# A change to a kernel

A Trainium2 kernel in raw Bass. Each change is traced through the code before it is run; then its result is given, and at the end why.

## The inputs

From the reference program:

~~~python
kernel_name = 'mk_cond_seq_d2_seqx_r4_29a394'
~~~

The reference program's inputs, by name, type and shape:

~~~text
x: float32 [16, 256, 256]
cond_2048: float32 [16, 512]
mask_BxSx1_fk1: float32 [16, 256, 1]
mask_BxS_ik0: int32 [16, 256]
L0_cond_ln_w: float32 [256]
L0_cond_ln_b: float32 [256]
L0_cond_Wq: float32 [256, 256]
L0_cond_bq: float32 [256]
L0_cond_Wk: float32 [256, 256]
L0_cond_bk: float32 [256]
L0_cond_Wv: float32 [256, 256]
L0_cond_bv: float32 [256]
L0_cond_W_emb: float32 [512, 512]
L0_cond_b_emb: float32 [512]
L0_cond_ln2_w: float32 [256]
L0_cond_ln2_b: float32 [256]
L0_cond_W_out: float32 [256, 256]
L0_cond_b_out: float32 [256]
L1_cond_norm_scale: float32 [256]
L1_cond_norm_bias: float32 [256]
L1_cond_Wq: float32 [256, 256]
L1_cond_bq: float32 [256]
L1_cond_Wk: float32 [256, 256]
L1_cond_bk: float32 [256]
L1_cond_Wv: float32 [256, 256]
L1_cond_bv: float32 [256]
L1_cond_film_emb_W: float32 [512, 512]
L1_cond_film_emb_b: float32 [512]
L1_cond_film_norm_scale: float32 [256]
L1_cond_film_norm_bias: float32 [256]
L1_cond_film_out_W: float32 [256, 256]
L1_cond_film_out_b: float32 [256]
~~~

## The kernel

This version passes the check below. Parts that the changes do not touch are left out, as marked.

~~~python
from contextlib import ExitStack
import concourse.bass as bass
from concourse import mybir
P = 128
ACT = mybir.ActivationFunctionType
ALU = mybir.AluOpType
F32 = mybir.dt.float32
F16 = mybir.dt.float16
I32 = mybir.dt.int32
AX_X = mybir.AxisListType.X
EPS = 1e-5
Z_SCALE = 256.0
W_SCALE = 64.0
G_SCALE = 64.0
QKV_SCALE = Z_SCALE * W_SCALE
OUT_SCALE = G_SCALE * W_SCALE * 2.0
MASK0 = 1.0e6
MASK1 = 1.0e30
BIG = 3.0e38
class Step:
    def __init__(self, base, front, layer=None):
        self.base, self.front, self.layer = base, front, layer
        self.static = layer is None
# ... lines 24 to 26 left out
        self.index = step.base + k
        self.parity = k % 2
        self.static = step.static
        self.exists = not step.static or 0 <= k < sequences * layers
        self.layer = k // sequences if step.static else step.layer
        self.sequence = self.index - self.layer * sequences
# ... lines 33 to 36 left out
def two_layers(nc, x, cond_t, mask0_row, mask1_row, mask0_col, mask1_col, identity, indicators,
               columns, rows, w_in, w_emb, w_out, out):
    B, S, D = x.shape
    L = w_in.shape[0]
    TE = w_emb.shape[1]
    T, C, EC = S // P, D // P, TE // P
    DH = (32, 16)
    HEADS = [D // d for d in DH]
    HC = [P // d for d in DH]
    N = T * D
    LAST = B * L
    assert T == 2 and C == 2 and L == 2 and B % 2 == 0
    x_dram = x.rearrange("b (t p) f -> p b t f", p=P)
    out_dram = out.rearrange("b (t p) f -> p b t f", p=P)
    mask_dram = nc.dram_tensor("mask_rows", (L, B, S), F32, kind="Internal").ap()
    ctx = ExitStack()
    with ctx:
        def sb(name, shape, dt=F32):
            return ctx.enter_context(nc.sbuf_tensor(name, shape, dt))
        def pair(name, shape, dt=F32):
            return [sb(f"{name}{i}", shape, dt) for i in range(2)]
        def bank(name):
            return ctx.enter_context(nc.psum_tensor(name, [P, 512], F32))
        def sem(name):
            return ctx.enter_context(nc.semaphore(name))
        x_all = sb("x_all", [P, B * N])
# ... lines 63 to 65 left out
        col = sb("col", [P, L * 18])
        w_raw = [sb(f"w_raw{l}", [P, C * 3 * D]) for l in range(L)]
        wo_raw = [sb(f"wo_raw{l}", [P, C * D]) for l in range(L)]
        bo = 2 * D
        wemb = [sb(f"wemb{l}", [P, EC * 2 * D]) for l in range(L)]
        row_b = [sb(f"row_b{l}", [P, 3 * D]) for l in range(L)]
        w_hi = [sb(f"w_hi{l}", [P, C * 3 * D], F16) for l in range(L)]
        w_lo = [sb(f"w_lo{l}", [P, C * 3 * D], F16) for l in range(L)]
        lnw = [sb(f"lnw{l}", [P, C]) for l in range(L)]
        wo_hi = [sb(f"wo_hi{l}", [P, C * D], F16) for l in range(L)]
        wo_lo = [sb(f"wo_lo{l}", [P, C * D], F16) for l in range(L)]
        ln_b = [sb(f"ln_b{l}", [P, C * P]) for l in range(L)]
        ck = [sb(f"ck{l}", [P, C]) for l in range(L)]
        bias_hi_lo = [sb(f"bias_hi_lo{l}", [P, 2 * D], F16) for l in range(L)]
        bias_row, bias_tmp = sb("bias_row", [64, 2 * D]), sb("bias_tmp", [64, 2 * D])
        sel_q = sb("sel_q", [P, P], F16)
        cond = sb("cond", [P, EC * B])
        cond_s = sb("cond_s", [P, EC * B])
        cond_t2 = sb("cond_t2", [P, EC * B])
        film = sb("film", [P, 4 * B])
# ... lines 86 to 88 left out
        m0r = sb("m0r", [B, S])
        m1r = sb("m1r", [B, S], I32)
        m_add = [sb(f"m_add{l}", [B, S]) for l in range(L)]
        neg_half = sb("neg_half", [P, T])
        x_stats, x_mv, x_rstd = pair("x_stats", [P, T * 6]), pair("x_mv", [P, T * 2]), pair("x_rstd", [P, T])
        x_ve, y_ve, x_nm, x_shift = (pair(n, [P, T]) for n in ("x_ve", "y_ve", "x_nm", "x_shift"))
        z, z_hi, z_lo = pair("z", [P, N]), pair("z_hi", [P, N], F16), pair("z_lo", [P, N], F16)
        m_row, k_add = pair("m_row", [P, S]), pair("k_add", [P, C * S])
# ... lines 97 to 114 left out
        ps_att = bank("ps_att")
        ps_y = [bank(f"ps_y{t}") for t in range(T)]
        const_in, cond_in, col_in, mask_in = map(sem, ("const_in", "cond_in", "col_in", "mask_in"))
        w_in_s = [sem(f"w_in{l}") for l in range(L)]
        w_late_in = [sem(f"w_late_in{l}") for l in range(L)]
        x_in = [sem(f"x_in{i}") for i in range(2)]
        m_row_in = [sem(f"m_row_in{i}") for i in range(2)]
        mask_rows_made, mask_rows_out = sem("mask_rows_made"), sem("mask_rows_out")
        ln_b_ready, lnw_ready, w_hi_made, w_ready = map(sem, ("ln_b_ready", "lnw_ready", "w_hi_made", "w_ready"))
        wo_hi_made, wo_ready = map(sem, ("wo_hi_made", "wo_ready"))
        rows_done, rows_made, rows_scaled, rows_split = map(sem, ("rows_done", "rows_made", "rows_scaled", "rows_split"))
        rows_ready, ck_done, ck_made, ck_ready = map(sem, ("rows_ready", "ck_done", "ck_made", "ck_ready"))
        film_done, film_made, film_mixed, item_col_ready = map(
            sem, ("film_done", "film_made", "film_mixed", "item_col_ready"))
        cond_tanh, cond_silu, vmask_made = map(sem, ("cond_tanh", "cond_silu", "vmask_made"))
        neg_half_made, sel_cleared, sel_made, ind_made, block_mask_made = map(
            sem, ("neg_half_made", "sel_cleared", "sel_made", "ind_made", "block_mask_made"))
        x_bn, x_stats_ready, x_powered, x_shift_ready, z_ready = map(
            sem, ("x_bn", "x_stats_ready", "x_powered", "x_shift_ready", "z_ready"))
# ... lines 134 to 138 left out
        k_rsum_ready, att_done, att_s_ready, att_t_done, att_t_ready = map(
            sem, ("k_rsum_ready", "att_done", "att_s_ready", "att_t_done", "att_t_ready"))
# ... lines 141 to 146 left out
        x_plus_ready, o_done, x_new, out_out = map(sem, ("x_plus_ready", "o_done", "x_new", "out_out"))
# ... lines 148 to 155 left out
        def steps(engine, run):
            for front in range(0, 6):
                run(Step(0, front))
            with engine.Fori(6, B - 1, 2) as r:
                for u in range(2):
                    run(Step(r, u, 0))
            for front in range(B, B + 6):
                run(Step(0, front))
            with engine.Fori(B + 6, LAST - 1, 2) as r:
                for u in range(2):
                    run(Step(r, u, 1))
            for front in range(LAST, LAST + 4):
                run(Step(0, front))
        def at(step, back):
            return Item(step, back, B, L)
        def part(tile, i, width=D):
            return tile[:, i * width:(i + 1) * width]
        @block.sync
        def _(sp):
            sp.dma_start(col[:, :], columns).then_inc(col_in, 16)
            sp.dma_start(w_raw[0][:, :].rearrange("p (c n) -> p c n", c=C),
                         w_in[0].rearrange("(c p) n -> p c n", p=P)).then_inc(w_in_s[0], 16)
            sp.dma_start(m0r[:, :], mask0_row).then_inc(mask_in, 16)
            sp.dma_start(m1r[:, :], mask1_row).then_inc(mask_in, 16)
            sp.dma_start(row_b[0][:, :], rows[0].partition_broadcast(P)).then_inc(w_in_s[0], 16)
            sp.wait_ge(mask_rows_made, L)
            for l in range(L):
                sp.dma_start(mask_dram[l], m_add[l][:, :]).then_inc(mask_rows_out, 16)
            sp.wait_ge(mask_rows_out, 16 * L)
            def step(s):
                m, done = at(s, 0), at(s, 4)
                if m.exists:
                    j, p = m.index, m.parity
                    if not m.first_two:
                        sp.wait_ge(k_add_ready, j - 1)
                    row = mask_dram[m.layer, m.sequence] if m.static else mask_dram[m.layer, bass.ds(m.sequence, 1), :].rearrange("a n -> (a n)")
                    sp.dma_start(m_row[p][:, :], row.partition_broadcast(P)).then_inc(m_row_in[p], 16)
                if s.static and s.front == 2:
                    with sp.Fori(2, B - 1, 2) as b:
                        for u in range(2):
                            sp.wait_ge(x_in[u], 8 * b)
                            sp.dma_start(x_all[:, bass.ds((b + u) * N, N)].rearrange("p (a t f) -> p a t f", a=1, t=T),
                                         x_dram[:, bass.ds(b + u, 1)]).then_inc(x_in[u], 16)
                if done.exists and done.layer == 1:
                    sp.wait_ge(x_new, done.index + 1)
                    sp.dma_start(out_dram[:, bass.ds(done.sequence, 1)],
                                 x_all[:, bass.ds(done.sequence * N, N)].rearrange("p (a t f) -> p a t f", a=1, t=T))\
                      .then_inc(out_out, 16)
            steps(sp, step)
            sp.wait_ge(out_out, 16 * B)
        @block.scalar
        def _(act):
# ... lines 208 to 211 left out
            act.dma_start(cond[:, :], cond_t).then_inc(cond_in, 16)
            act.dma_start(m0c[:, :], mask0_col).then_inc(cond_in, 16)
            act.dma_start(m1c[:, :], mask1_col).then_inc(cond_in, 16)
            for l in range(L):
                if l:
                    act.dma_start(w_raw[l][:, :].rearrange("p (c n) -> p c n", c=C),
                                  w_in[l].rearrange("(c p) n -> p c n", p=P)).then_inc(w_in_s[l], 16)
                    act.dma_start(row_b[l][:, :], rows[l].partition_broadcast(P)).then_inc(w_in_s[l], 16)
                act.dma_start(wo_raw[l][:, :].rearrange("p (c n) -> p c n", c=C),
                              w_out[l].rearrange("(c p) n -> p c n", p=P)).then_inc(w_late_in[l], 16)
                act.dma_start(wemb[l][:, :].rearrange("p (c n) -> p c n", c=EC),
                              w_emb[l].rearrange("(c p) n -> p c n", p=P)).then_inc(w_late_in[l], 16)
            def cond_half_tanh():
                act.wait_ge(cond_in, 48)
                nc.scalar.activation(cond_t2[:, :], cond[:, :], ACT.Tanh, scale=0.5).then_inc(cond_tanh, 1)
            def weights_high(l):
                W = 3 * D
                act.wait_ge(lnw_ready, l + 1)
                act.wait_ge(w_in_s[l], 32)
                for c in range(C):
                    last = nc.scalar.activation(part(w_hi[l], c, W), part(w_raw[l], c, W), ACT.Copy,
                                                scale=lnw[l][:, c:c + 1])
                last.then_inc(w_hi_made, 1)
            def out_weights_high(l):
                act.wait_ge(w_late_in[l], 32)
                nc.scalar.activation(wo_hi[l][:, :], wo_raw[l][:, :], ACT.Copy, scale=W_SCALE).then_inc(wo_hi_made, 1)
# ... lines 238 to 243 left out
            def exps_turned(a):
                j, p = a.index, a.parity
                act.wait_ge(eqt_done, j + 1)
                if not a.first_two:
                    act.wait_ge(y_done, j - 1)
                nc.scalar.activation(eq_t[p][:, :], ps_qy[:, :], ACT.Copy).then_inc(eq_t_ready, 1)
                act.wait_ge(ekr_done, j + 1)
                nc.scalar.activation(ek_row[p][:, :], ps_eo[:, :], ACT.Copy).then_inc(ek_row_ready, 1)
# ... lines 252 to 261 left out
            def exp_q(a):
                j, p = a.index, a.parity
                act.wait_ge(q_sub_ready, T * j + T)
                if not a.first_two:
                    act.wait_ge(eqt_done, j - 1)
                nc.scalar.activation(eq[p][:, :], q_sub[p][:, :], ACT.Exp, scale=1.0 / QKV_SCALE).then_inc(eq_ready, 1)
# ... lines 268 to 300 left out
            def v_masked(a, t):
                j, p = a.index, a.parity
                act.wait_ge(q_sub_ready, T * j + t + 1)
                if t == 0:
                    act.wait_ge(vcol_ready, j + 1)
                    if not a.first_two:
                        act.wait_ge(att_done, j - 1)
                nc.scalar.activation(part(v[p], t), ps_qv[t][:, D:2 * D], ACT.Copy, scale=vcol[p][:, t:t + 1])\
                  .then_inc(v_ready, 1)
            weights_high(0)
            def step(s):
                f, tz, pr, aa, o = (at(s, back) for back in range(5))
                if s.static and s.front == 2:
                    cond_half_tanh()
                    out_weights_high(0)
                if s.static and s.front == 4:
                    weights_high(1)
                if s.static and s.front == 5:
                    out_weights_high(1)
                if aa.exists:
                    exps_turned(aa)
                if tz.exists:
                    z_high(tz)
                if o.exists:
                    condition(o)
                if aa.exists and aa.layer == 1:
                    att_turned(aa)
                if o.exists:
                    g_high(o)
                if pr.exists:
                    v_masked(pr, 0)
                    exp_k(pr)
                if f.exists:
                    normalise(f)
                if pr.exists:
                    exp_q(pr)
                    v_masked(pr, 1)
            steps(act, step)
        @block.gpsimd
        def _(pool):
            pool.wait_ge(neg_half_made, 1)
            def indicators_in_place():
                pool.wait_ge(const_in, 32)
                first = 0
                for l in range(L):
                    for p in range(2):
                        for c in range(C):
                            base = c * (P + HC[l]) + P
                            last = pool.tensor_copy(att_e[l][p][:, base:base + HC[l]], head_ind[:, first:first + HC[l]])
                    first += HC[l]
                last.then_inc(ind_made, 1)
# ... lines 352 to 374 left out
            def v_columns(a):
                j, p = a.index, a.parity
                if a.starts_layer and a.layer == 0:
                    pool.wait_ge(vmask_made, 1)
                if not a.first_two:
                    pool.wait_ge(v_ready, T * (j - 1))
                first = a.sequence * 6 + 2 * C
                pool.tensor_copy(vcol[p][:, :], item_col[a.layer][:, bass.ds(first, T)]).then_inc(vcol_ready, 1)
# ... lines 383 to 400 left out
            def add_out_bias(a):
                j, p = a.index, a.parity
                if a.starts_layer:
                    pool.wait_ge(w_in_s[a.layer], 32)
                if a.layer == 0:
                    pool.wait_ge(x_in[p], 8 * (j - p) + 16)
                else:
                    pool.wait_ge(x_new, j - B + 1)
                if not a.first_two:
                    pool.wait_ge(x_new, j - 1)
                pool.tensor_tensor(x_plus[p][:, :].rearrange("p (t f) -> p t f", t=T),
# ... lines 412 to 414 left out
            def step(s):
                f, tz, o = at(s, 0), at(s, 1), at(s, 4)
                if o.exists:
                    y_normalise(o)
                    ab_columns(o)
                if f.exists:
                    x_scale(f)
                if o.exists:
                    add_out_bias(o)
                if f.exists:
                    k_addend(f)
                if tz.exists:
                    v_columns(tz)
                if s.static and s.front == 1:
                    indicators_in_place()
            steps(pool, step)
        @block.vector
        def _(dve):
            vec = nc.vector
            def constants():
                vec.memset(neg_half[:, :], -0.5).then_inc(neg_half_made, 1)
                for l in range(L):
                    vec.memset(bias_hi_lo[l][:, :], 0.0)
                vec.memset(sel_q[:, :], 0.0).then_inc(sel_cleared, 1)
                dve.wait_ge(sel_cleared, 1)
                for r in (0, 32):
                    last = vec.memset(sel_q[r:r + 1, :], Z_SCALE)
                last.then_inc(sel_made, 1)
            def mask_rows():
                dve.wait_ge(mask_in, 32)
                vec.tensor_scalar(m_add[0][:, :], m0r[:, :], -1.0, MASK0 * QKV_SCALE, ALU.add, ALU.mult)\
                   .then_inc(mask_rows_made, 1)
                vec.tensor_scalar(m_add[1][:, :], m1r[:, :], 1.0, -MASK1, ALU.is_equal, ALU.mult)\
                   .then_inc(mask_rows_made, 1)
            def block_masks():
                dve.wait_ge(const_in, 32)
                first = 0
                for l in range(L):
                    last = vec.tensor_copy(block_mask[l][:, :].rearrange("p (h d) -> p h d", d=DH[l]),
                                           head_ind[:, first:first + HC[l]].unsqueeze(2).to_broadcast([P, HC[l], DH[l]]))
                    first += HC[l]
                last.then_inc(block_mask_made, 1)
            def value_masks():
                dve.wait_ge(cond_in, 48)
                for t in range(T):
                    it = [item_col[l][:, :].rearrange("p (b k) -> p k b", k=6)[:, 2 * C + t, :] for l in range(L)]
                    vec.tensor_scalar(it[0], m0c[:, t * B:(t + 1) * B], 1.0 / QKV_SCALE, None, ALU.mult)
                    last = vec.tensor_scalar(it[1], m1c[:, t * B:(t + 1) * B], 1.0, 1.0 / QKV_SCALE,
                                             ALU.not_equal, ALU.mult)
                last.then_inc(vmask_made, 1)
            def ln_bias(l):
                dve.wait_ge(col_in, 16)
                for c in range(C):
                    b = col[:, 18 * l + 2 + c:18 * l + 3 + c]
                    last = vec.tensor_copy(ln_b[l][:, c * P:(c + 1) * P], b.to_broadcast([P, P]))
                last.then_inc(ln_b_ready, 1)
            def weight_scale(l):
                vec.tensor_scalar(lnw[l][:, :], col[:, 18 * l:18 * l + C], W_SCALE, None, ALU.mult).then_inc(lnw_ready, 1)
            def layer_weights(l):
                W = 3 * D
                dve.wait_ge(w_hi_made, l + 1)
                for c in range(C):
                    last = vec.scalar_tensor_tensor(part(w_lo[l], c, W), part(w_raw[l], c, W), lnw[l][:, c:c + 1],
                                                    part(w_hi[l], c, W), ALU.mult, ALU.subtract)
                last.then_inc(w_ready, 1)
            def out_weights(l):
                dve.wait_ge(wo_hi_made, l + 1)
                vec.scalar_tensor_tensor(wo_lo[l][:, :], wo_raw[l][:, :], W_SCALE, wo_hi[l][:, :],
                                         ALU.mult, ALU.subtract).then_inc(wo_ready, 1)
            def k_bias(l, bank):
                dve.wait_ge(ck_done, l + 1)
                vec.tensor_tensor(ck[l][:, :], bank[:, 0:C], col[:, 18 * l + 4:18 * l + 6], ALU.add).then_inc(ck_made, 1)
                dve.wait_ge(ck_made, l + 1)
                vec.tensor_scalar(ck[l][:, :], ck[l][:, :], QKV_SCALE, None, ALU.mult).then_inc(ck_ready, 1)
            def row_biases(l, bank):
                dve.wait_ge(rows_done, l + 1)
                if l:
                    dve.wait_ge(rows_ready, l)
                vec.tensor_tensor(bias_row[:, 0:2 * D], bank[0:64, :], row_b[l][0:64, 0:2 * D], ALU.add)\
                   .then_inc(rows_made, 1)
                dve.wait_ge(rows_made, l + 1)
                vec.tensor_scalar(bias_tmp[:, :], bias_row[:, :], W_SCALE, None, ALU.mult).then_inc(rows_scaled, 1)
                dve.wait_ge(rows_scaled, l + 1)
                vec.tensor_copy(bias_hi_lo[l][0:64, :], bias_tmp[:, :]).then_inc(rows_split, 1)
                dve.wait_ge(rows_split, l + 1)
                vec.tensor_tensor(bias_hi_lo[l][32:64, :], bias_tmp[32:64, :], bias_hi_lo[l][32:64, :],
                                  ALU.subtract).then_inc(rows_ready, 1)
            def silu_cond():
                dve.wait_ge(cond_tanh, 1)
                vec.scalar_tensor_tensor(cond_s[:, :], cond_t2[:, :], 1.0, cond[:, :], ALU.add, ALU.mult)\
                   .then_inc(cond_silu, 1)
            def film_columns(l, bank, first):
                base = 18 * l
                dve.wait_ge(film_done, l + 1)
                if l:
                    dve.wait_ge(item_col_ready, l)
                for e in range(2 * C):
                    last = vec.tensor_scalar(film[:, e * B:(e + 1) * B], bank[:, first + e * B:first + (e + 1) * B], 0.5,
                                             col[:, base + 6 + e:base + 7 + e], ALU.mult, ALU.add)
                last.then_inc(film_made, 1)
                dve.wait_ge(film_made, l + 1)
                it = item_col[l][:, :].rearrange("p (b k) -> p k b", k=6)
                for c in range(C):
                    l2w, l2b = col[:, base + 10 + c:base + 11 + c], col[:, base + 12 + c:base + 13 + c]
                    vec.tensor_scalar(it[:, 2 * c, :], film[:, c * B:(c + 1) * B], 1.0, l2w, ALU.add, ALU.mult)
                    last = vec.tensor_scalar(it[:, 2 * c + 1, :], film[:, c * B:(c + 1) * B], 1.0, l2b, ALU.add, ALU.mult)
                last.then_inc(film_mixed, 1)
                dve.wait_ge(film_mixed, l + 1)
                for c in range(C):
                    last = vec.tensor_tensor(it[:, 2 * c + 1, :], it[:, 2 * c + 1, :],
                                             film[:, (C + c) * B:(C + c + 1) * B], ALU.add)
                last.then_inc(item_col_ready, 1)
            def x_statistics(a):
                j, p = a.index, a.parity
                if a.layer == 0:
                    dve.wait_ge(x_in[p], 8 * (j - p) + 16)
                else:
                    dve.wait_ge(x_new, j - B + 1)
                for t in range(T):
                    last = vec.bn_stats(x_stats[p][:, 6 * t:6 * t + 6], x_all[:, bass.ds(a.sequence * N + t * D, D)])
                last.then_inc(x_bn, 1)
            def x_aggregate(a):
                j, p = a.index, a.parity
                free = [] if a.first_two else [(x_shift_ready, j - 1)]
                wait_apart(dve, a, (x_bn, j + 1), *free)
                for t in range(T):
                    last = vec.bn_aggr(x_mv[p][:, 2 * t:2 * t + 2], x_stats[p][:, 6 * t:6 * t + 6])
                last.then_inc(x_stats_ready, 1)
# ... lines 543 to 547 left out
            def k_shift(a):
                j, p = a.index, a.parity
                free = [] if a.first_two else [(ek_ready, j - 1)]
                wait_apart(dve, a, (k_done, j + 1), (k_add_ready, j + 1), *free)
                for c in range(C):
                    last = vec.tensor_tensor_reduce(out=part(k_neg[p], c), in0=part(ps_zk, c), in1=part(k_add[p], c),
                                                    scale=-1.0 / QKV_SCALE, scalar=BIG, op0=ALU.add, op1=ALU.min,
                                                    accum_out=k_neg_max[p][:, c:c + 1])
                last.then_inc(k_neg_ready, 1)
            def q_maximum(a, t):
                j, p, l = a.index, a.parity, a.layer
                dve.wait_ge(qv_done[t], j + 1)
                q = ps_qv[t][:, 0:D].rearrange("p (h d) -> p h d", d=DH[l])
                vec.tensor_reduce(q_max[p][:, t * 16:t * 16 + HEADS[l]], q, AX_X, ALU.max).then_inc(q_max_ready, 1)
            def q_shift(a, t):
                j, p, l = a.index, a.parity, a.layer
                dve.wait_ge(q_max_ready, T * j + t + 1)
                if t == 0 and not a.first_two:
                    dve.wait_ge(eq_ready, j - 1)
                q = ps_qv[t][:, 0:D].rearrange("p (h d) -> p h d", d=DH[l])
                q_m = q_max[p][:, t * 16:t * 16 + HEADS[l]]
                vec.tensor_tensor(part(q_sub[p], t).rearrange("p (h d) -> p h d", d=DH[l]), q,
                                  q_m.unsqueeze(2).to_broadcast([P, HEADS[l], DH[l]]), ALU.subtract)\
                   .then_inc(q_sub_ready, 1)
# ... lines 572 to 587 left out
            def y_views(a):
                W = P + HC[a.layer]
# ... lines 590 to 631 left out
            def residual(a):
                j = a.index
                dve.wait_ge(o_done, j + 1)
                dve.wait_ge(x_plus_ready, j + 1)
                vec.scalar_tensor_tensor(x_all[:, bass.ds(a.sequence * N, N)], ps_eo[:, :], 1.0 / OUT_SCALE,
                                         x_plus[a.parity][:, :], ALU.mult, ALU.add).then_inc(x_new, 1)
            constants()
            ln_bias(0)
            for l in range(L):
                weight_scale(l)
            mask_rows()
            layer_weights(0)
            def step(s):
                f, tz, pr, aa, o = (at(s, back) for back in range(5))
                if aa.exists:
                    k_sums(aa)
                if f.exists:
                    x_statistics(f)
                    x_aggregate(f)
                if s.static and s.front == 0:
                    k_bias(0, ps_y[0])
                    row_biases(0, ps_att)
                    block_masks()
                    value_masks()
                if pr.exists:
                    q_maximum(pr, 0)
                    q_shift(pr, 0)
                if tz.exists:
                    z_low(tz)
                if aa.exists:
                    att_scale(aa)
                if o.exists:
                    gate(o)
                if pr.exists:
                    q_maximum(pr, 1)
                if o.exists:
                    g_low(o)
                if aa.exists:
                    y_sums(aa)
                    y_divide(aa)
                    y_statistics(aa)
                    y_aggregate(aa)
                if pr.exists:
                    q_shift(pr, 1)
                if o.exists:
                    residual(o)
                if tz.exists:
                    k_shift(tz)
                if s.static and s.front == 2:
                    silu_cond()
                    out_weights(0)
                    film_columns(0, ps_y[0], 0)
                if s.static and s.front == 3:
                    ln_bias(1)
                    row_biases(1, ps_att)
                if s.static and s.front == 4:
                    k_bias(1, ps_att)
                    film_columns(1, ps_att, 64)
                    layer_weights(1)
                if s.static and s.front == 5:
                    out_weights(1)
            steps(dve, step)
        @block.tensor
        def _(pe):
            mm, turn = nc.tensor.matmul, nc.tensor.transpose
            W = 3 * D
            def row_bias_products(l, bank):
                pe.wait_ge(w_in_s[l], 32)
                pe.wait_ge(ln_b_ready, l + 1)
                if l:
                    pe.wait_ge(att_s_ready, 1)
                for c in range(C):
                    last = mm(bank[:, :], ln_b[l][:, c * P:(c + 1) * P], w_raw[l][:, c * W + D:(c + 1) * W],
                              start=(c == 0), stop=(c == C - 1))
                last.then_inc(rows_done, 1)
            def k_bias_products(l, bank):
                if l:
                    pe.wait_ge(rows_ready, l + 1)
                    pe.wait_ge(att_s_ready, 2)
                for d in range(C):
                    for c in range(C):
                        last = mm(bank[:, d:d + 1], w_raw[l][:, c * W + d * P:c * W + (d + 1) * P],
                                  ln_b[l][:, c * P:c * P + 1], start=(c == 0), stop=(c == C - 1))
                last.then_inc(ck_done, 1)
            def film_products(l, bank, first):
                pe.wait_ge(w_late_in[l], 32)
                pe.wait_ge(cond_silu, 1)
                pe.wait_ge(ck_made, l + 1)
                for e in range(2 * C):
                    for c in range(EC):
                        last = mm(bank[:, first + e * B:first + (e + 1) * B],
                                  wemb[l][:, c * 2 * D + e * P:c * 2 * D + (e + 1) * P],
                                  cond_s[:, c * B:(c + 1) * B], start=(c == 0), stop=(c == EC - 1))
                last.then_inc(film_done, 1)
            def turn_z(a):
                j, p = a.index, a.parity
                pe.wait_ge(z_ready, j + 1)
                if not (a.static and a.index == 0):
                    pe.wait_ge(k_neg_ready, j)
                for c in range(C):
                    for t in range(T):
                        last = turn(ps_zk[:, c * S + t * P:c * S + (t + 1) * P],
                                    z[p][:, t * D + c * P:t * D + (c + 1) * P], ident[:, :])
                last.then_inc(zt_done, 1)
# ... lines 736 to 784 left out
            def attend(a):
                j, p, l = a.index, a.parity, a.layer
                pe.wait_ge(ek_row_ready, j + 1)
                pe.wait_ge(v_ready, T * j + T)
                if a.static and a.index == 0:
                    pe.wait_ge(rows_ready, 1)
                elif a.static and a.index == 1:
                    pe.wait_ge(rows_ready, 2)
                elif a.static and a.index == 2:
                    pe.wait_ge(item_col_ready, 2)
                if not (a.static and a.index == 0):
                    if a.after_layer1:
                        pe.wait_ge(att_t_ready, j - B)
# ... lines 798 to 810 left out
            def attention_out(a):
                j, p, l = a.index, a.parity, a.layer
                E = P + HC[l]
# ... lines 814 to 850 left out
                                      start=(n == 0), stop=(n == 3 * C - 1))
                            n += 1
                last.then_inc(o_done, 1)
            row_bias_products(0, ps_att)
            k_bias_products(0, ps_y[0])
            pe.wait_ge(const_in, 32)
            def step(s):
                tz, pr, aa, o = (at(s, back) for back in range(1, 5))
                if pr.exists:
                    project_qv(pr, 0)
                if aa.exists:
                    turn_exps(aa)
                if tz.exists:
                    turn_z(tz)
                if o.exists:
                    turn_y(o)
                if aa.exists:
                    attend(aa)
                turns = aa.exists and aa.layer == 1
                if pr.exists:
                    project_qv(pr, 1, (lambda: turn_att(aa)) if turns else None)
                elif turns:
                    turn_att(aa)
                if aa.exists:
                    attention_out(aa)
                if tz.exists:
                    project_k(tz)
                if o.exists:
                    project_out(o)
                if s.static and s.front == 2:
                    film_products(0, ps_y[0], 0)
                if s.static and s.front == 3:
                    row_bias_products(1, ps_att)
                if s.static and s.front == 4:
                    k_bias_products(1, ps_att)
                    film_products(1, ps_att, 64)
            steps(pe, step)
def kernel(**inputs):
    import numpy as np
# ... lines 890 to 892 left out
    P, B, S = 128, f["x"].shape[0], f["x"].shape[1]
# ... lines 894 to 900 left out
    def column(a):
        return a.reshape(-1, P).T
# ... lines 903 to 922 left out
    aps = {n: nc.dram_tensor(f"in_{n}", a.shape, mybir.dt.from_np(a.dtype), kind="ExternalInput").ap()
           for n, a in arrays.items()}
    out = nc.dram_tensor("out_0", f["x"].shape, F32, kind="ExternalOutput").ap()
# ... lines 926 to 929 left out
~~~

## The check

Each version is built for the chip and then run in the instruction-level simulator with its race detector on. The run must end, and the outputs must be finite and agree with the reference within bounds. A version can fail by a data race, a semaphore race, a deadlock, NaN or inf, wrong values, a read of memory that it has not written, or a refusal by the build. The simulator fills memory that was never written with NaN and refuses most reads of bytes that still belong to an earlier tile.

## Change 1, to the kernel above

~~~diff
--- before.py
+++ after.py
@@ -77,7 +77,7 @@
         ln_b = [sb(f"ln_b{l}", [P, C * P]) for l in range(L)]
         ck = [sb(f"ck{l}", [P, C]) for l in range(L)]
         bias_hi_lo = [sb(f"bias_hi_lo{l}", [P, 2 * D], F16) for l in range(L)]
-        bias_row, bias_tmp = sb("bias_row", [64, 2 * D]), sb("bias_tmp", [64, 2 * D])
+        bias_row, bias_scaled = sb("bias_row", [64, 2 * D]), sb("bias_scaled", [64, 2 * D])
         sel_q = sb("sel_q", [P, P], F16)
         cond = sb("cond", [P, EC * B])
         cond_s = sb("cond_s", [P, EC * B])
@@ -90,6 +90,7 @@
         m1r = sb("m1r", [B, S], I32)
         m_add = [sb(f"m_add{l}", [B, S]) for l in range(L)]
         neg_half = sb("neg_half", [P, T])
+        act_first = sb("act_first", [P, T])
         x_stats, x_mv, x_rstd = pair("x_stats", [P, T * 6]), pair("x_mv", [P, T * 2]), pair("x_rstd", [P, T])
         x_ve, y_ve, x_nm, x_shift = (pair(n, [P, T]) for n in ("x_ve", "y_ve", "x_nm", "x_shift"))
         z, z_hi, z_lo = pair("z", [P, N]), pair("z_hi", [P, N], F16), pair("z_lo", [P, N], F16)
@@ -116,13 +117,14 @@
         ps_y = [bank(f"ps_y{t}") for t in range(T)]
         const_in, cond_in, col_in, mask_in = map(sem, ("const_in", "cond_in", "col_in", "mask_in"))
         w_in_s = [sem(f"w_in{l}") for l in range(L)]
+        rows_in = [sem(f"rows_in{l}") for l in range(L)]
         w_late_in = [sem(f"w_late_in{l}") for l in range(L)]
-        x_in = [sem(f"x_in{i}") for i in range(2)]
+        x_in = [sem(f"x_in{i}") for i in range(4)]
         m_row_in = [sem(f"m_row_in{i}") for i in range(2)]
         mask_rows_made, mask_rows_out = sem("mask_rows_made"), sem("mask_rows_out")
         ln_b_ready, lnw_ready, w_hi_made, w_ready = map(sem, ("ln_b_ready", "lnw_ready", "w_hi_made", "w_ready"))
         wo_hi_made, wo_ready = map(sem, ("wo_hi_made", "wo_ready"))
-        rows_done, rows_made, rows_scaled, rows_split = map(sem, ("rows_done", "rows_made", "rows_scaled", "rows_split"))
+        rows_done, rows_made, rows_split = map(sem, ("rows_done", "rows_made", "rows_split"))
         rows_ready, ck_done, ck_made, ck_ready = map(sem, ("rows_ready", "ck_done", "ck_made", "ck_ready"))
         film_done, film_made, film_mixed, item_col_ready = map(
             sem, ("film_done", "film_made", "film_mixed", "item_col_ready"))
@@ -172,12 +174,18 @@
             return tile[:, i * width:(i + 1) * width]
         @block.sync
         def _(sp):
-            sp.dma_start(col[:, :], columns).then_inc(col_in, 16)
-            sp.dma_start(w_raw[0][:, :].rearrange("p (c n) -> p c n", c=C),
-                         w_in[0].rearrange("(c p) n -> p c n", p=P)).then_inc(w_in_s[0], 16)
-            sp.dma_start(m0r[:, :], mask0_row).then_inc(mask_in, 16)
-            sp.dma_start(m1r[:, :], mask1_row).then_inc(mask_in, 16)
-            sp.dma_start(row_b[0][:, :], rows[0].partition_broadcast(P)).then_inc(w_in_s[0], 16)
+            def load(tile, source, sem):
+                sp.dma_start(tile, source).then_inc(sem, 16)
+            def load_chunked(tile, source, chunks, sem):
+                load(tile[:, :].rearrange("p (c n) -> p c n", c=chunks), source.rearrange("(c p) n -> p c n", p=P), sem)
+            def load_sequences(first, n, sem):
+                load(x_all[:, first * N:(first + n) * N].rearrange("p (a t f) -> p a t f", a=n, t=T),
+                     x_dram[:, first:first + n], sem)
+            load(col[:, :], columns, col_in)
+            load(m0r[:, :], mask0_row, mask_in)
+            load(m1r[:, :], mask1_row, mask_in)
+            load_chunked(w_raw[0], w_in[0], C, w_in_s[0])
+            load(row_b[0][:, :], rows[0].partition_broadcast(P), rows_in[0])
             sp.wait_ge(mask_rows_made, L)
             for l in range(L):
                 sp.dma_start(mask_dram[l], m_add[l][:, :]).then_inc(mask_rows_out, 16)
@@ -188,14 +196,23 @@
                     j, p = m.index, m.parity
                     if not m.first_two:
                         sp.wait_ge(k_add_ready, j - 1)
-                    row = mask_dram[m.layer, m.sequence] if m.static else mask_dram[m.layer, bass.ds(m.sequence, 1), :].rearrange("a n -> (a n)")
+                    if m.static:
+                        row = mask_dram[m.layer, m.sequence]
+                    else:
+                        row = mask_dram[m.layer, bass.ds(m.sequence, 1), :].rearrange("a n -> (a n)")
                     sp.dma_start(m_row[p][:, :], row.partition_broadcast(P)).then_inc(m_row_in[p], 16)
+                if s.static and s.front == 0:
+                    load_chunked(wo_raw[0], w_out[0], C, w_late_in[0])
+                    load_chunked(wemb[0], w_emb[0], EC, w_late_in[0])
+                if s.static and s.front == 1:
+                    load_sequences(2, 4, x_in[2])
                 if s.static and s.front == 2:
-                    with sp.Fori(2, B - 1, 2) as b:
-                        for u in range(2):
-                            sp.wait_ge(x_in[u], 8 * b)
-                            sp.dma_start(x_all[:, bass.ds((b + u) * N, N)].rearrange("p (a t f) -> p a t f", a=1, t=T),
-                                         x_dram[:, bass.ds(b + u, 1)]).then_inc(x_in[u], 16)
+                    load_chunked(w_raw[1], w_in[1], C, w_in_s[1])
+                    load(row_b[1][:, :], rows[1].partition_broadcast(P), rows_in[1])
+                if s.static and s.front == 3:
+                    load_sequences(6, B - 6, x_in[3])
+                    load_chunked(wo_raw[1], w_out[1], C, w_late_in[1])
+                    load_chunked(wemb[1], w_emb[1], EC, w_late_in[1])
                 if done.exists and done.layer == 1:
                     sp.wait_ge(x_new, done.index + 1)
                     sp.dma_start(out_dram[:, bass.ds(done.sequence, 1)],
@@ -212,26 +229,18 @@
             act.dma_start(cond[:, :], cond_t).then_inc(cond_in, 16)
             act.dma_start(m0c[:, :], mask0_col).then_inc(cond_in, 16)
             act.dma_start(m1c[:, :], mask1_col).then_inc(cond_in, 16)
-            for l in range(L):
-                if l:
-                    act.dma_start(w_raw[l][:, :].rearrange("p (c n) -> p c n", c=C),
-                                  w_in[l].rearrange("(c p) n -> p c n", p=P)).then_inc(w_in_s[l], 16)
-                    act.dma_start(row_b[l][:, :], rows[l].partition_broadcast(P)).then_inc(w_in_s[l], 16)
-                act.dma_start(wo_raw[l][:, :].rearrange("p (c n) -> p c n", c=C),
-                              w_out[l].rearrange("(c p) n -> p c n", p=P)).then_inc(w_late_in[l], 16)
-                act.dma_start(wemb[l][:, :].rearrange("p (c n) -> p c n", c=EC),
-                              w_emb[l].rearrange("(c p) n -> p c n", p=P)).then_inc(w_late_in[l], 16)
+            act.wait_ge(neg_half_made, 1)
+            nc.scalar.activation(act_first[:, :], neg_half[:, :], ACT.Exp)
             def cond_half_tanh():
                 act.wait_ge(cond_in, 48)
                 nc.scalar.activation(cond_t2[:, :], cond[:, :], ACT.Tanh, scale=0.5).then_inc(cond_tanh, 1)
             def weights_high(l):
                 W = 3 * D
                 act.wait_ge(lnw_ready, l + 1)
-                act.wait_ge(w_in_s[l], 32)
-                for c in range(C):
-                    last = nc.scalar.activation(part(w_hi[l], c, W), part(w_raw[l], c, W), ACT.Copy,
-                                                scale=lnw[l][:, c:c + 1])
-                last.then_inc(w_hi_made, 1)
+                act.wait_ge(w_in_s[l], 16)
+                for c in range(C):
+                    nc.scalar.activation(part(w_hi[l], c, W), part(w_raw[l], c, W), ACT.Copy,
+                                         scale=lnw[l][:, c:c + 1]).then_inc(w_hi_made, 1)
             def out_weights_high(l):
                 act.wait_ge(w_late_in[l], 32)
                 nc.scalar.activation(wo_hi[l][:, :], wo_raw[l][:, :], ACT.Copy, scale=W_SCALE).then_inc(wo_hi_made, 1)
@@ -307,16 +316,8 @@
                         act.wait_ge(att_done, j - 1)
                 nc.scalar.activation(part(v[p], t), ps_qv[t][:, D:2 * D], ACT.Copy, scale=vcol[p][:, t:t + 1])\
                   .then_inc(v_ready, 1)
-            weights_high(0)
             def step(s):
                 f, tz, pr, aa, o = (at(s, back) for back in range(5))
-                if s.static and s.front == 2:
-                    cond_half_tanh()
-                    out_weights_high(0)
-                if s.static and s.front == 4:
-                    weights_high(1)
-                if s.static and s.front == 5:
-                    out_weights_high(1)
                 if aa.exists:
                     exps_turned(aa)
                 if tz.exists:
@@ -335,10 +336,30 @@
                 if pr.exists:
                     exp_q(pr)
                     v_masked(pr, 1)
+                if s.static and s.front == 0:
+                    weights_high(0)
+                    cond_half_tanh()
+                if s.static and s.front == 2:
+                    out_weights_high(0)
+                if s.static and s.front == 3:
+                    weights_high(1)
+                if s.static and s.front == B:
+                    out_weights_high(1)
             steps(act, step)
         @block.gpsimd
         def _(pool):
             pool.wait_ge(neg_half_made, 1)
+            def row_bias_pairs(l):
+                pool.wait_ge(sel_made, 1)
+                pool.wait_ge(rows_made, l + 1)
+                pool.tensor_scalar(bias_hi_lo[l][0:64, :], bias_row[:, :], W_SCALE, 1.0, ALU.mult, ALU.mult)\
+                    .then_inc(rows_split, 1)
+                pool.tensor_scalar(bias_scaled[:, :], bias_row[:, :], W_SCALE, 1.0, ALU.mult, ALU.mult)\
+                    .then_inc(rows_split, 1)
+                pool.wait_ge(rows_split, 2 * l + 2)
+                pool.tensor_tensor(bias_hi_lo[l][32:64, :], bias_scaled[32:64, :], bias_hi_lo[l][32:64, :],
+                                   ALU.subtract).then_inc(rows_ready, 1)
+                pool.wait_ge(rows_ready, l + 1)
             def indicators_in_place():
                 pool.wait_ge(const_in, 32)
                 first = 0
@@ -401,11 +422,8 @@
             def add_out_bias(a):
                 j, p = a.index, a.parity
                 if a.starts_layer:
-                    pool.wait_ge(w_in_s[a.layer], 32)
-                if a.layer == 0:
-                    pool.wait_ge(x_in[p], 8 * (j - p) + 16)
-                else:
-                    pool.wait_ge(x_new, j - B + 1)
+                    pool.wait_ge(rows_in[a.layer], 16)
+                pool.wait_ge(x_stats_ready, j + 1)
                 if not a.first_two:
                     pool.wait_ge(x_new, j - 1)
                 pool.tensor_tensor(x_plus[p][:, :].rearrange("p (t f) -> p t f", t=T),
@@ -426,16 +444,19 @@
                 if tz.exists:
                     v_columns(tz)
                 if s.static and s.front == 1:
+                    row_bias_pairs(0)
                     indicators_in_place()
+                if s.static and s.front == 3:
+                    row_bias_pairs(1)
             steps(pool, step)
         @block.vector
         def _(dve):
             vec = nc.vector
             def constants():
                 vec.memset(neg_half[:, :], -0.5).then_inc(neg_half_made, 1)
+                vec.memset(sel_q[:, :], 0.0).then_inc(sel_cleared, 1)
                 for l in range(L):
                     vec.memset(bias_hi_lo[l][:, :], 0.0)
-                vec.memset(sel_q[:, :], 0.0).then_inc(sel_cleared, 1)
                 dve.wait_ge(sel_cleared, 1)
                 for r in (0, 32):
                     last = vec.memset(sel_q[r:r + 1, :], Z_SCALE)
@@ -472,8 +493,8 @@
                 vec.tensor_scalar(lnw[l][:, :], col[:, 18 * l:18 * l + C], W_SCALE, None, ALU.mult).then_inc(lnw_ready, 1)
             def layer_weights(l):
                 W = 3 * D
-                dve.wait_ge(w_hi_made, l + 1)
-                for c in range(C):
+                for c in range(C):
+                    dve.wait_ge(w_hi_made, C * l + c + 1)
                     last = vec.scalar_tensor_tensor(part(w_lo[l], c, W), part(w_raw[l], c, W), lnw[l][:, c:c + 1],
                                                     part(w_hi[l], c, W), ALU.mult, ALU.subtract)
                 last.then_inc(w_ready, 1)
@@ -488,28 +509,22 @@
                 vec.tensor_scalar(ck[l][:, :], ck[l][:, :], QKV_SCALE, None, ALU.mult).then_inc(ck_ready, 1)
             def row_biases(l, bank):
                 dve.wait_ge(rows_done, l + 1)
+                dve.wait_ge(rows_in[l], 16)
                 if l:
                     dve.wait_ge(rows_ready, l)
-                vec.tensor_tensor(bias_row[:, 0:2 * D], bank[0:64, :], row_b[l][0:64, 0:2 * D], ALU.add)\
+                vec.tensor_tensor(bias_row[:, :], bank[0:64, :], row_b[l][0:64, 0:2 * D], ALU.add)\
                    .then_inc(rows_made, 1)
-                dve.wait_ge(rows_made, l + 1)
-                vec.tensor_scalar(bias_tmp[:, :], bias_row[:, :], W_SCALE, None, ALU.mult).then_inc(rows_scaled, 1)
-                dve.wait_ge(rows_scaled, l + 1)
-                vec.tensor_copy(bias_hi_lo[l][0:64, :], bias_tmp[:, :]).then_inc(rows_split, 1)
-                dve.wait_ge(rows_split, l + 1)
-                vec.tensor_tensor(bias_hi_lo[l][32:64, :], bias_tmp[32:64, :], bias_hi_lo[l][32:64, :],
-                                  ALU.subtract).then_inc(rows_ready, 1)
             def silu_cond():
                 dve.wait_ge(cond_tanh, 1)
                 vec.scalar_tensor_tensor(cond_s[:, :], cond_t2[:, :], 1.0, cond[:, :], ALU.add, ALU.mult)\
                    .then_inc(cond_silu, 1)
-            def film_columns(l, bank, first):
+            def film_columns(l, bank):
                 base = 18 * l
                 dve.wait_ge(film_done, l + 1)
                 if l:
                     dve.wait_ge(item_col_ready, l)
                 for e in range(2 * C):
-                    last = vec.tensor_scalar(film[:, e * B:(e + 1) * B], bank[:, first + e * B:first + (e + 1) * B], 0.5,
+                    last = vec.tensor_scalar(film[:, e * B:(e + 1) * B], bank[:, e * B:(e + 1) * B], 0.5,
                                              col[:, base + 6 + e:base + 7 + e], ALU.mult, ALU.add)
                 last.then_inc(film_made, 1)
                 dve.wait_ge(film_made, l + 1)
@@ -526,9 +541,9 @@
                 last.then_inc(item_col_ready, 1)
             def x_statistics(a):
                 j, p = a.index, a.parity
-                if a.layer == 0:
-                    dve.wait_ge(x_in[p], 8 * (j - p) + 16)
-                else:
+                if a.static and j in (0, 1, 2):
+                    dve.wait_ge(x_in[j], 16)
+                if a.layer == 1:
                     dve.wait_ge(x_new, j - B + 1)
                 for t in range(T):
                     last = vec.bn_stats(x_stats[p][:, 6 * t:6 * t + 6], x_all[:, bass.ds(a.sequence * N + t * D, D)])
@@ -636,11 +651,10 @@
                 vec.scalar_tensor_tensor(x_all[:, bass.ds(a.sequence * N, N)], ps_eo[:, :], 1.0 / OUT_SCALE,
                                          x_plus[a.parity][:, :], ALU.mult, ALU.add).then_inc(x_new, 1)
             constants()
-            ln_bias(0)
             for l in range(L):
+                ln_bias(l)
                 weight_scale(l)
             mask_rows()
-            layer_weights(0)
             def step(s):
                 f, tz, pr, aa, o = (at(s, back) for back in range(5))
                 if aa.exists:
@@ -649,10 +663,11 @@
                     x_statistics(f)
                     x_aggregate(f)
                 if s.static and s.front == 0:
-                    k_bias(0, ps_y[0])
-                    row_biases(0, ps_att)
                     block_masks()
                     value_masks()
+                    k_bias(0, ps_y[0])
+                if s.static and s.front == 1:
+                    layer_weights(0)
                 if pr.exists:
                     q_maximum(pr, 0)
                     q_shift(pr, 0)
@@ -677,18 +692,22 @@
                     residual(o)
                 if tz.exists:
                     k_shift(tz)
+                if s.static and s.front == 1:
+                    row_biases(0, ps_att)
+                    silu_cond()
                 if s.static and s.front == 2:
-                    silu_cond()
+                    film_columns(0, ps_y[0])
+                if s.static and s.front == 3:
                     out_weights(0)
-                    film_columns(0, ps_y[0], 0)
-                if s.static and s.front == 3:
-                    ln_bias(1)
                     row_biases(1, ps_att)
                 if s.static and s.front == 4:
                     k_bias(1, ps_att)
-                    film_columns(1, ps_att, 64)
                     layer_weights(1)
                 if s.static and s.front == 5:
+                    dve.wait_ge(x_in[3], 16)
+                if s.static and s.front == B:
+                    film_columns(1, ps_att)
+                if s.static and s.front == B + 1:
                     out_weights(1)
             steps(dve, step)
         @block.tensor
@@ -696,9 +715,8 @@
             mm, turn = nc.tensor.matmul, nc.tensor.transpose
             W = 3 * D
             def row_bias_products(l, bank):
-                pe.wait_ge(w_in_s[l], 32)
-                pe.wait_ge(ln_b_ready, l + 1)
                 if l:
+                    pe.wait_ge(w_in_s[l], 16)
                     pe.wait_ge(att_s_ready, 1)
                 for c in range(C):
                     last = mm(bank[:, :], ln_b[l][:, c * P:(c + 1) * P], w_raw[l][:, c * W + D:(c + 1) * W],
@@ -706,20 +724,25 @@
                 last.then_inc(rows_done, 1)
             def k_bias_products(l, bank):
                 if l:
-                    pe.wait_ge(rows_ready, l + 1)
                     pe.wait_ge(att_s_ready, 2)
+                else:
+                    pe.wait_ge(w_in_s[l], 16)
+                    pe.wait_ge(ln_b_ready, L)
                 for d in range(C):
                     for c in range(C):
                         last = mm(bank[:, d:d + 1], w_raw[l][:, c * W + d * P:c * W + (d + 1) * P],
                                   ln_b[l][:, c * P:c * P + 1], start=(c == 0), stop=(c == C - 1))
                 last.then_inc(ck_done, 1)
-            def film_products(l, bank, first):
+            def film_products(l, bank):
                 pe.wait_ge(w_late_in[l], 32)
                 pe.wait_ge(cond_silu, 1)
-                pe.wait_ge(ck_made, l + 1)
+                if l:
+                    pe.wait_ge(att_s_ready, B - 2)
+                else:
+                    pe.wait_ge(ck_made, 1)
                 for e in range(2 * C):
                     for c in range(EC):
-                        last = mm(bank[:, first + e * B:first + (e + 1) * B],
+                        last = mm(bank[:, e * B:(e + 1) * B],
                                   wemb[l][:, c * 2 * D + e * P:c * 2 * D + (e + 1) * P],
                                   cond_s[:, c * B:(c + 1) * B], start=(c == 0), stop=(c == EC - 1))
                 last.then_inc(film_done, 1)
@@ -786,12 +809,12 @@
                 j, p, l = a.index, a.parity, a.layer
                 pe.wait_ge(ek_row_ready, j + 1)
                 pe.wait_ge(v_ready, T * j + T)
-                if a.static and a.index == 0:
-                    pe.wait_ge(rows_ready, 1)
-                elif a.static and a.index == 1:
-                    pe.wait_ge(rows_ready, 2)
-                elif a.static and a.index == 2:
-                    pe.wait_ge(item_col_ready, 2)
+                if a.static and a.index in (0, 1):
+                    pe.wait_ge(rows_made, a.index + 1)
+                if a.static and a.index == 2:
+                    pe.wait_ge(ck_made, 2)
+                if a.static and a.index == B - 2:
+                    pe.wait_ge(film_made, 2)
                 if not (a.static and a.index == 0):
                     if a.after_layer1:
                         pe.wait_ge(att_t_ready, j - B)
@@ -851,7 +874,6 @@
                                       start=(n == 0), stop=(n == 3 * C - 1))
                             n += 1
                 last.then_inc(o_done, 1)
-            row_bias_products(0, ps_att)
             k_bias_products(0, ps_y[0])
             pe.wait_ge(const_in, 32)
             def step(s):
@@ -862,6 +884,8 @@
                     turn_exps(aa)
                 if tz.exists:
                     turn_z(tz)
+                if s.static and s.front == 1:
+                    row_bias_products(0, ps_att)
                 if o.exists:
                     turn_y(o)
                 if aa.exists:
@@ -878,12 +902,13 @@
                 if o.exists:
                     project_out(o)
                 if s.static and s.front == 2:
-                    film_products(0, ps_y[0], 0)
+                    film_products(0, ps_y[0])
                 if s.static and s.front == 3:
                     row_bias_products(1, ps_att)
                 if s.static and s.front == 4:
                     k_bias_products(1, ps_att)
-                    film_products(1, ps_att, 64)
+                if s.static and s.front == B:
+                    film_products(1, ps_att)
             steps(pe, step)
 def kernel(**inputs):
     import numpy as np
~~~

### Trace

1. Hunks in order:
- `bias_tmp` becomes `bias_scaled`. `act_first` ([P,T] fp32, 8 bytes per partition) is new.
- Semaphores: `rows_in` x2 new, `x_in` grows from 2 to 4, `rows_scaled` gone.
- SP: loads go through helpers. Sequences 2..5 signal `x_in[2]`, 6..B-1 signal `x_in[3]`. Later-weight loads move from ACT to SP fronts 0, 2, 3.
- ACT: a first Exp; `w_hi_made` per chunk; prologue and weight steps move to fronts 0, 2, 3, B.
- Pool: `row_bias_pairs` takes over the hi/lo split; `add_out_bias` waits `rows_in` and `x_stats_ready`.
- DVE: memset order, `layer_weights` waits, shorter `row_biases`, `film_columns` from column 0, `x_statistics` waits, new placement.
- PE: `row_bias_products(0)` moves to front 1, `film_products(1)` to front B; waits in `attend` change.

2. Can x be read early? `x_statistics` has `if a.static and j in (0, 1, 2): dve.wait_ge(x_in[j], 16)`. Items 0 and 1 use the old value, 8*0+16 = 16. Item 2 waits for the single four-sequence DMA, so items 3, 4, 5 follow on the same queue. Item 6 enters in the Fori, after `dve.wait_ge(x_in[3], 16)` at the end of front 5. Each new semaphore has one DMA, so only the full 16 meets the wait. The lines (208 to 211) that load items 0 and 1 are not printed.

3. Pool's `add_out_bias` lost its `x_in` wait. It waits `x_stats_ready >= j+1`, which `x_aggregate` raises once per item, after `x_bn` and hence after DVE's x wait. For layer 1, DVE first waits `x_new >= j-B+1`, so the chain includes the residual write. For `row_b`, `rows_in[a.layer]` 16 has one DMA each. Closed.

4. Weights, layer 0: SP raises `w_in_s[0]` once to 16. PE's first call, `k_bias_products(0)`, waits 16 and `ln_b_ready` L = 2. Both `ln_bias` calls run before `mask_rows`, giving 2. `row_bias_products(0)` has no wait of its own, but it follows on PE. For layer 1 it waits `w_in_s[1]` 16; `ln_b[1]` is covered by the 2. ACT waits the same 16.

5. `w_hi_made` now rises C = 2 per layer: values 1, 2, then 3, 4. `layer_weights` waits `C*l+c+1` = 1, 2, 3, 4. Any unprinted waiter cannot be inspected; the printed readers agree. `weight_scale(0)` follows `ln_bias(0)`, whose `col_in` wait covers `col`.

6. Bias pairs. Who writes the bytes first? DVE memsets `bias_hi_lo` after the first `sel_q` memset and before the row memsets that raise `sel_made`. Pool waits `sel_made`, which sits on a later DVE instruction, and the Trainium skill's PSUM page calls the VectorE queue strict FIFO with engine-attached updates firing on completion. Pool waits `rows_made >= l+1`, issues two `tensor_scalar` ops from `bias_row`, then waits `rows_split` 2l+2 = 2, then 4, exactly both increments. The subtraction reads `bias_scaled[32:64]` and `bias_hi_lo[l][32:64]`, both [32, 2D] in SBUF, so no Pool operand lies in PSUM. The numbers match the old sequence: the high part rounds to fp16 and rows 32..63 hold the remainder.

7. Reuse for l = 1: DVE waits `rows_ready >= 1` before rewriting `bias_row`; Pool waits `rows_ready >= 1` at the end of its first call before `bias_scaled` is rewritten. No hole there.

8. Does PE still see the finished pairs? `k_bias_products(1)` and `attend` dropped their `rows_ready` waits. `project_qv` is not printed; its first run (front 2) precedes the old `attend` wait (front 3), so nothing printed ordered layer 0 there. For layer 1, item B is far later: Pool's `k_addend` runs after `row_bias_pairs(1)`, raises `k_add_ready`, DVE's `k_shift` waits it and raises `k_neg_ready`, and `turn_z` waits that. Order holds for layer 1 from printed lines.

9. Bank `ps_att`. Front 1: `row_bias_products(0)` writes; DVE reads; `attend(0)` at front 3 waits `rows_made` 1. End of front 3: layer 1 products wait `att_s_ready` 1. `attend(1)` waits `rows_made` 2. `k_bias_products(1)` waits `att_s_ready` 2 at front 4, and the DVE bias read is already covered on PE by `attend(1)`. `attend(2)`, front 5, waits `ck_made` 2. At front B the newest attended item is B-3, so items 0..B-3 give `att_s_ready` B-2, the waited value. `attend(B-2)` falls at front B+1, a static step, and waits `film_made` 2, raised after DVE's film reads. No two engines meet in the bank.

10. Film at column 0: layer 0 uses `ps_y[0]`, where columns 0..1 held k bias; PE waits `ck_made` 1. Write and read columns both became `e*B`. `cond_s` is made at DVE front 1 from ACT front 0's tanh, before PE front 2.

11. Late layer 1 data: `item_col[1]` is finished at DVE front B and used from item B at front B+4; `value_masks` writes the other columns. `out_weights(1)` at DVE front B+1 precedes DVE's later work for item B, on which `project_out(B)` depends; its own waits are not printed. `wo_hi[1]` is written at ACT front B, and DVE waits `wo_hi_made` 2.

12. Deadlock?
- Front 0: SP needs `mask_rows_made` 2, raised after `mask_in` 32 alone. DVE's `k_bias(0)` needs PE, which needs only w and ln loads.
- Front 1: DVE `layer_weights(0)` needs ACT front 0. PE issues `turn_z(0)`, row products, then `project_k(0)`; DVE does `k_shift(0)` then `row_biases(0)`; Pool, after `k_addend(1)`, waits `rows_made` 1. PE front 2 then gets `rows_ready`.
- Front 3: DVE's `row_biases(1)` waits PE's end of front 3, which needs `att_s_ready` 1 from earlier. Pool waits last in its step, after supplying `k_addend(3)`.
- SP fronts 2 and 3 wait `k_add_ready` 1 and 2, supplied from Pool's fronts 0 and 1; no printed line makes those depend on SP's later loads. DVE's `x_in[3]` wait at front 5 needs only SP front 3.
- Front B: film products precede `film_columns(1)`, and the waits point backwards.

13. Small items. ACT's first Exp reads `neg_half` after `neg_half_made`; `act_first` has no reader. Three more semaphores net, and one more SBUF tensor of 8 bytes per partition. No printed line still uses `bias_tmp` or `rows_scaled`. The multi-sequence DMA has equal shapes on both sides, [P, n, T, D].

14. Weighing: no printed line leaves an access unordered. The riskiest new access is the film write into `ps_att` at front B, closed by `att_s_ready, B - 2` before it and `film_made, 2` at `attend(B-2)`. Residual doubt lies in unprinted waits. The forecast is a pass.

Verdict before the run: it passes the check (chance of passing: 86 in 100).

### Result

The version passed the check.

## Why change 1 passed

A near version failed with a data race:

~~~text
RaceCondition: Serialization hazard (Pool instruction with Q7 core 0 reading SBUF partitions 32-47 then Pool instruction with Q7 core 2 reading SBUF partitions 32-47): the earlier instruction is Pool instruction #21 and engine Pool is only synchronized with Pool instructions through #20 when the current instruction issues; two Q7 cores both reading, or both writing, the same 16 SBUF partitions at the same time can corrupt data and hang the Pool engine (seen on trn2 hardware). Make the Pool engine wait for the earlier instruction's completion before it issues the current one.
Earlier instruction:
[cut]
~~~

From that version to this one:

~~~diff
--- before.py
+++ after.py
@@ -360,4 +360,5 @@
                 pool.tensor_tensor(bias_hi_lo[l][32:64, :], bias_scaled[32:64, :], bias_hi_lo[l][32:64, :],
                                    ALU.subtract).then_inc(rows_ready, 1)
+                pool.wait_ge(rows_ready, l + 1)
             def indicators_in_place():
                 pool.wait_ge(const_in, 32)
~~~

The fragile place is `row_bias_pairs`. Its `pool.tensor_tensor(bias_hi_lo[l][32:64, :], ...)` starts at partition 32, so core 0 handles partitions 32-47. An operand that starts at partition 0 gives those partitions to core 2.

After the first call, `indicators_in_place` copies `head_ind[:, first:first + HC[l]]` from partition 0. Its `pool.wait_ge(const_in, 32)` concerns a DMA and does not order Pool against itself. `pool.wait_ge(rows_ready, l + 1)` does, because the subtraction itself increments `rows_ready`.

The near version lacks only that line. Its message names core 0, then core 2, both reading partitions 32-47, with Pool synchronized through #20 and not #21. Likely #20 is the second `tensor_scalar`, covered by `pool.wait_ge(rows_split, 2 * l + 2)`, #21 is the subtraction, and the later instruction is the first `tensor_copy`; the cut message does not name them.

The rule for two reads comes from the message. The Trainium skill's GPSIMD page states the related one: consecutive Pool instructions are not a barrier between Q7 cores. Before change 1 the split ran on the vector engine, so no Pool cores were involved.

On a chip. No chip run of this version is shown, and a pass in the simulator leaves that open.

The trace in hindsight. The forecast was right, but the deciding risk was missed. Step 7 cites the `rows_ready` wait only for reuse of `bias_scaled`, and step 6 checks data order; neither considers which Q7 core serves partitions 32-47.

Step 12 is false in "raised after `mask_in` 32 alone": `mask_rows` also follows both `ln_bias` calls, hence `dve.wait_ge(col_in, 16)`. No cycle results. Step 11 is false in "used from item B at front B+4": Pool's `v_columns(tz)` already reads `item_col[1]` for item B at front B+1, though only the columns that `value_masks` wrote.

In step 12, "PE front 2 then gets `rows_ready`" rests on unprinted `project_qv`; no PE wait on it is printed. Step 9's count of `att_s_ready` rests on unprinted `att_scale`, and step 8 also leans on unprinted `k_addend`. The result settles the doubts over unprinted waits for the simulated run.

To carry over. When work moves to Pool with an operand starting at a partition other than 0, check that Pool waits for that instruction's own completion before an instruction that maps the same 16 partitions to another core, even if both only read.
